# A change to a kernel

A Trainium2 kernel in raw Bass. Each change is traced through the code before it is run; then its result is given, and at the end why.

## The inputs

From the reference program:

~~~python
kernel_name = 'mk_conv_preact_d4_conv_nchw64_r2_d1e8b8'
~~~

The reference program's inputs, by name, type and shape:

~~~text
x: float32 [32, 32, 32, 32]
L0_conv_Wg: float32 [32, 8]
L0_conv_bg: float32 [8]
L0_conv_Wexp: float32 [8, 32, 32, 3, 3]
L0_conv_bexp: float32 [8, 32]
L1_conv_w_route: float32 [4, 32]
L1_conv_b_route: float32 [4]
L1_conv_w_experts: float32 [4, 32, 32, 3, 3]
L2_conv_codebook: float32 [512, 32]
L3_conv_w_grid: float32 [18, 32]
L3_conv_b_grid: float32 [18]
L3_conv_w_conv: float32 [32, 32, 3, 3]
~~~

## The kernel

This version passes the check below. Parts that the changes do not touch are left out, as marked.

~~~python
from contextlib import ExitStack
import numpy as np
import concourse.bass as bass
from concourse import mybir
ALU = mybir.AluOpType
ACT = mybir.ActivationFunctionType
AX = mybir.AxisListType
F32 = mybir.dt.float32
I32 = mybir.dt.int32
U32 = mybir.dt.uint32
BF16 = mybir.dt.bfloat16
F16 = mybir.dt.float16
B, C, H, W = 32, 32, 32, 32
PIX = H * W
IMG = 4
GROUPS = B // IMG
P = IMG * C
PS = 8
NV = H // PS + 1
PATCHES = NV * NV
# ... lines 21 to 23 left out
CUT = PS * WIN + 1
E0 = 8
HALF = 4
ROWN = NV * PS * PS
E1 = 4
G1 = W + 2
TAPS = 9
CODES = 512
CCH = CODES // 128
TILES = PIX // 128
CORN = 4
TROWS = 9 * 128
XP3 = TROWS + G1 + 2
ROW = TAPS * CORN * C
TC = TAPS * C
EPS = 1e-5
AHEAD = 3
STORED_AHEAD = 16 * (IMG + 1)
PARTS = 3
# ... lines 43 to 45 left out
def build(nc, A, out):
    ctx = ExitStack()
    with ctx:
        def sb(name, shape, dt=F32):
            return ctx.enter_context(nc.sbuf_tensor(name, shape, dt))
        def bank(name):
            return ctx.enter_context(nc.psum_tensor(name, [128, 512], F32))
        def sem(name):
            return ctx.enter_context(nc.semaphore(name))
        ident = sb("ident_sb", [128, 128])
        pick = sb("pick_sb", [IMG * E0, 2 * IMG, 128])
        sume = sb("sume_sb", [128, C])
        same = sb("same_sb", [128, 128])
        iota = sb("iota_sb", [128, CODES], F16)
# ... lines 60 to 62 left out
        bexp = sb("bexp_sb", [128, 2])
# ... lines 64 to 68 left out
        cb2 = sb("cb2", [128, CODES])
        negone = sb("negone", [C, 1])
        codes = sb("codes", [128, CCH * C])
        codes_b = sb("codes_b", [128, PARTS, CCH * C], BF16)
        wgrid = sb("wgrid", [128, IMG * 2 * TAPS])
        bgrid = sb("bgrid", [128, 2 * TAPS])
        wc = sb("wc", [128, 3, C])
        xres = sb("xres", [128, PIX])
        xfin = sb("xfin", [128, PIX])
        xlast = sb("xlast", [128, PIX])
# ... lines 79 to 83 left out
        xp0 = sb("xp0", [128, G0 * G0])
        arena = sb("arena", [128, IMG * PATCHES * CUT])
# ... lines 86 to 101 stand in the diff
        yb = blocks[:, NV * ROWN:2 * NV * ROWN]
        xp1 = sb("xp1", [128, G1 * G1])
        sm1 = sb("sm1", [128, 4, E1])
        mix = sb("mix", [128, TC])
        bd1 = sb("bd1", [128, TAPS, 128])
        xn2 = sb("xn2", [128, PIX])
        xs2 = sb("xs2", [128, IMG, 128])
        onehot = sb("onehot", [128, 2, CODES], BF16)
        onehot_t = sb("onehot_t", [128, 2, CODES], BF16)
        ident_b = sb("ident_b", [128, 128], BF16)
        top = sb("top", [128, 2, 8])
        code = sb("code", [128, 2, 8], U32)
        q2 = sb("q2", [128, PIX])
        xp3 = sb("xp3", [128, XP3])
# ... lines 116 to 123 left out
        w_slot = sb("w_slot", [128, TILES, TAPS * CORN])
        ring = sb("ring", [128, TILES, ROW])
        pair = sb("pair", [128, TAPS, 2, C])
        samp = sb("samp", [128, TC])
        samp_t = sb("samp_t", [128, 3, 128])
        fin = sb("fin", [128, PIX])
        P0, P1, P2, P3, P4, P5, PT, PO = [bank(f"bank{n}") for n in range(8)]
        PP = [P0, P1, P2, P3, P4]
        SCORES = [P0, P1, P3, P5]
# ... lines 133 to 135 left out
        loaded = sem("loaded")
        zeroed = sem("zeroed")
        sq_ready = sem("sq_ready")
        norms_ready = sem("norms_ready")
        x_loaded = sem("x_loaded")
        x3_ready = sem("x3_ready")
# ... lines 142 to 147 stand in the diff
        diff_ready = sem("diff_ready")
        exp_ready = sem("exp_ready")
# ... lines 150 to 153 left out
        conv0_done = sem("conv0_done")
        relu_done = sem("relu_done")
        gated = sem("gated")
        sum0_done = sem("sum0_done")
        yc_done = sem("yc_done")
# ... lines 159 to 169 left out
        score_done = sem("score_done")
        onehot_ready = sem("onehot_ready")
        turned = sem("turned")
# ... lines 173 to 185 left out
        tile_ready = sem("tile_ready")
        samp_ready = sem("samp_ready")
        samp_turned = sem("samp_turned")
        samp_sb = sem("samp_sb")
        conv3_done = sem("conv3_done")
        fin_ready = sem("fin_ready")
        stored = sem("stored")
# ... lines 193 to 210 stand in the diff
                (w0[:], A["Wexp"]), (bexp[:], A["bexp"]), (bg[:], A["bg"].partition_broadcast(PATCHES)),
            ):
                sp.dma_start(dst, src).then_inc(loaded, 16)
            sp.wait_ge(zeroed, 1)
            for i in range(IMG):
# ... lines 216 to 227 stand in the diff
                sp.sem_inc(sp_passed, 1)
                sp.dma_start(win_dram.rearrange("i (c n) s -> (i c) (n s)", c=C),
                             win.rearrange("p n s -> p (n s)")).then_inc(win_out, 16)
                sp.wait_ge(win_out, 16 * (g + 1))
                sp.sem_inc(sp_passed, 1)
                sp.wait_ge(tabled[IMG - 1], 16 * g)
                sp.sem_inc(sp_passed, 1)
                for i in range(IMG):
                    for dy in range(3):
                        n = CUT if dy == 2 else CUT - 1
# ... lines 238 to 243 stand in the diff
                    sp.dma_start(y_dram[i].rearrange("(p c) s -> c p s", c=C),
                                 yc[C * i:C * (i + 1), :].rearrange("c (p s) -> c p s", s=PS * PS)
# ... lines 246 to 253 stand in the diff
                    for q in range(CORN):
                        f = (q // 2) * G1 + q % 2
                        sp.dma_start(xs3[C * q:C * (q + 1), i % 2, :],
                                     xp3[C * i:C * (i + 1), f:f + TROWS]).then_inc(xs3_loaded[i % 2], 16)
                def write_table(i):
                    sp.wait_ge(cells_sb, 3 * (IMG * g + i + 1))
                    sp.sem_inc(sp_passed, 1)
                    if not isinstance(g, int):
                        sp.wait_ge(samp_ready, TILES * (IMG * (g - 1) + i + 1))
                        sp.sem_inc(sp_passed, 1)
                    sp.dma_start(table[i].rearrange("(n p) c -> p n c", p=128),
                                 cells.rearrange("p (n c) -> p n c", c=128)).then_inc(tabled[i], 16)
                sp.wait_ge(xn3_ready, g + 1)
                shift(0)
                shift(1)
                for i in range(IMG):
                    write_table(i)
# ... lines 271 to 287 stand in the diff
            def seen(n):
                pool.wait_ge(gathered[n % 2], 16 * TAPS * (TILES * IMG // 2 * g + n // 2 + 1))
                pool.sem_inc(tile_ready, 1)
            with pool.Fori(0, GROUPS) as g:
                for i in range(IMG):
                    pool.wait_ge(tabled[i], 16 * (g + 1))
                    for t in range(TILES):
                        n = TILES * i + t
                        pool.wait_ge(granted, IMG * TILES * g + n + 1)
                        pool.sem_inc(pool_passed, 1)
# ... lines 298 to 306 left out
        def _(act):
            for i in range(IMG):
                r = slice(C * i, C * (i + 1))
                act.dma_start(wmix[r], A["w_mix"]).then_inc(loaded, 16)
                act.dma_start(wroute[r], A["w_route"]).then_inc(loaded, 16)
            act.dma_start(broute[:], A["b_route"].partition_broadcast(128)).then_inc(loaded, 16)
            act.dma_start(cb2[0:C, :], A["codebook_t"]).then_inc(loaded, 16)
            act.dma_start(codes[:].rearrange("p (k c) -> p k c", c=C),
                          A["codebook"].rearrange("(k p) c -> p k c", p=128)).then_inc(loaded, 16)
            act.dma_start(iota_f, A["code_iota"]).then_inc(loaded, 16)
            act.dma_start(bgrid[:], A["b_grid"].partition_broadcast(128)).then_inc(loaded, 16)
# ... lines 318 to 360 stand in the diff
                    n = IMG * (TILES * g + t) + i
                    act.wait_ge(score_done, n - 3 + AHEAD)
                    act.copy(xs2[0:C, i, :], xn2[C * i:C * (i + 1), bass.ds(128 * t, 128)]
                             ).then_inc(staged2, 1)
                def turn(t, i):
                    n = IMG * (TILES * g + t) + i
                    act.wait_ge(turned, n + 1 + AHEAD)
                    act.wait_ge(q_done, n - 1 + AHEAD)
                    act.copy(onehot_t[:, i % 2, :], P2[:, :]).then_inc(turned_sb, 1)
                def codes_out(t):
                    act.wait_ge(q_done, IMG * (TILES * g + t + 1) + AHEAD)
                    act.copy(qx[:, bass.ds(t, 1), :].rearrange("p a c -> p (a c)"), P4[:, 0:128]).then_inc(qx_ready, 1)
                def body(t, first, last):
                    for i in range(IMG):
                        if i == 0:
                            stage(t, IMG - 1)
# ... lines 377 to 386 stand in the diff
                with act.Fori(1, TILES - 1) as t:
# ... lines 388 to 393 stand in the diff
                         xp3[:, 0:G1 * G1].rearrange("p (h w) -> p h w", w=G1)[:, 1:H + 1, 1:W + 1]
                         ).then_inc(flat3_ready, 1)
                def cells_copy(i):
                    for b in range(3):
                        act.wait_ge(cells_t, IMG * g + i + 1)
                        if b == 0:
                            if i > 0:
                                act.wait_ge(tabled[i - 1], 16 * (g + 1))
                            else:
                                act.wait_ge(tabled[IMG - 1], 16 * g)
                        m = 512 if b < 2 else 128
# ... lines 405 to 423 stand in the diff
                for h in range(2):
                    dve.bn_stats(stats[:, h, :], src[:, h * 512:(h + 1) * 512])
# ... lines 426 to 428 left out
                dve.tensor_scalar(ve[:], mv[:, 1:2], EPS, None, ALU.add).then_inc(var_ready, 1)
# ... lines 430 to 437 left out
                dve.drain()
                return dve.tensor_scalar(dst, src if len(dst.shape) == 2 else src.rearrange("p (h w) -> p h w", w=W),
# ... lines 440 to 467 stand in the diff
                dve.drain()
                for v in range(NV):
# ... lines 470 to 477 left out
                dve.tensor_reduce(win[:, :, WIN * WIN].rearrange("p (v h) -> p v h", h=NV),
                                  bass.AP(a.tensor, a.offset, [a.ap[0], [PS * NV, NV], [1, NV], [NV, WIN]]),
                                  AX.X, ALU.add)
# ... lines 481 to 488 stand in the diff
                dve.drain()
                dve.tensor_reduce(mx[:, 0], lg[:, 0], AX.X, ALU.max)
# ... lines 491 to 493 left out
                dve.tensor_tensor(lg[:, 1], lg[:, 0], per_image(mx[:, 0]), ALU.subtract).then_inc(diff_ready, 1)
# ... lines 495 to 506 left out
                dve.tensor_tensor(lg[:, 5], lg[:, 4], per_image(mx[:, 1]), ALU.mult).then_inc(route_ready, 1)
                dve.wait_ge(route_t, g + 1)
                dve.tensor_copy(rt_t[:], P0[0:IMG * E0, 64:64 + PATCHES]).then_inc(route_t_sb, 1)
                dve.wait_ge(route_b, g + 1)
# ... lines 511 to 529 stand in the diff
                    y = yb[:, ROWN * v:ROWN * v + PS * PS * (W // PS)].rearrange("p (h r q) -> p r h q", r=PS, q=PS)
                    dve.tensor_tensor(x, x, y, ALU.add)
# ... lines 532 to 547 left out
                for e in range(1, E1):
                    dve.drain()
                    dve.scalar_tensor_tensor(out=mix[:], in0=wmix[:, e, :], scalar=sm1[:, 0, e:e + 1], in1=mix[:],
                                             op0=ALU.mult, op1=ALU.add)
                dve.drain()
# ... lines 553 to 588 stand in the diff
                    dve.tensor_tensor(q2[:, c], PP[h][:, :], xn2[:, c], ALU.subtract)
                dve.tensor_copy(xlast[P - C:P, :], xfin[P - C:P, :]) if not isinstance(g, int) else None
# ... lines 591 to 593 left out
                dve.tensor_tensor(xfin[:], xres[:], q2[:], ALU.add).then_inc(x3_ready, 1)
                dve.drain()
                dve.wait_ge(xs3_loaded[1], 16 * CORN * IMG // 2 * g)
# ... lines 597 to 599 left out
                ht = TILES // 2
                for h in range(2):
                    for a in range(2):
# ... lines 603 to 610 stand in the diff
                                      grid[:, a:a + 1, :].broadcast_to([128, IMG, TILES * TAPS]), ALU.add)
                dve.drain()
# ... lines 613 to 638 left out
                for q in range(CORN):
                    wy = (far if q // 2 else over)[:, 1]
# ... lines 641 to 687 stand in the diff
            pe.sem_inc(score_done, AHEAD)
            pe.sem_inc(q_done, AHEAD)
            pe.sem_inc(turned, AHEAD)
            pe.sem_inc(samp_turned, AHEAD)
# ... lines 692 to 700 stand in the diff
                    m = pe.matmul(P0[0:PATCHES, E0 * i:E0 * (i + 1)], xs0[2 * C:3 * C, i, :, CUT - 1],
                                  wg[2 * C:3 * C, :], start=True, stop=True)
                m.then_inc(logit_ready, 1)
                pe.wait_ge(route_ready, 2 * g + 1)
                pe.sem_inc(pe_passed, 1)
                pe.transpose(P0[0:IMG * E0, 64:64 + PATCHES], lg[:, 5].rearrange("p i e -> p (i e)"),
                             ident[0:PATCHES, 0:PATCHES]).then_inc(route_t, 1)
# ... lines 708 to 713 left out
                pe.sem_inc(pe_passed, 1)
                def conv(v, i):
                    n = IMG * (NV * g + v) + i
                    pe.wait_ge(relu_done, 2 * (n - 1) + AHEAD)
                    for h in range(2):
                        for dx in range(3):
                            a = xs0[:, i, bass.ds(NV * v, NV), dx:CUT - 1]
                            a = bass.AP(a.tensor, a.offset, [a.ap[0], [CUT, NV], [WIN, PS], [1, PS]])
# ... lines 722 to 747 stand in the diff
                grid1 = xp1[:].rearrange("p (h w) -> p h w", w=G1)
                for h in range(2):
                    for k in range(TAPS):
                        y = H // 2 * h + k // 3
# ... lines 752 to 761 stand in the diff
                    pe.wait_ge(staged2, n + 1)
                    pe.wait_ge(onehot_ready, n - 3 + AHEAD)
                    pe.matmul(SCORES[i][:, :], xs2[:, i, :], cb2[:], start=True, stop=True).then_inc(score_done, 1)
                def turn(t, i):
                    n = IMG * (TILES * g + t) + i
                    pe.wait_ge(onehot_ready, n + 1 + AHEAD)
                    pe.wait_ge(turned_sb, n + AHEAD)
                    for c in range(CCH):
                        m = pe.matmul(P2[:, 128 * c:128 * (c + 1)], onehot[:, i % 2, 128 * c:128 * (c + 1)],
                                      ident_b[:], start=True, stop=True)
                    m.then_inc(turned, 1)
                def pick_code(t, i):
                    n = IMG * (TILES * g + t) + i
                    pe.wait_ge(turned_sb, n + 1 + AHEAD)
                    if i == 0:
                        pe.wait_ge(qx_ready, TILES * g + t)
                    for c in range(CCH):
                        for k in range(PARTS):
                            m = pe.matmul(P4[:, C * i:C * (i + 1)], onehot_t[:, i % 2, 128 * c:128 * (c + 1)],
                                          codes_b[:, k, C * c:C * (c + 1)],
                                          start=(c == 0 and k == 0), stop=(c == CCH - 1 and k == PARTS - 1))
                    m.then_inc(q_done, 1)
# ... lines 784 to 809 stand in the diff
                    n = IMG * 2 * TAPS
# ... lines 811 to 813 left out
                def table_t(i):
                    pe.wait_ge(xs3_loaded[i % 2], 16 * CORN * (IMG // 2 * g + i // 2 + 1))
                    pe.wait_ge(cells_sb, 3 * (IMG * g + i))
                    for c in range(TROWS // 128):
                        m = pe.transpose(PP[2 + c // 4][:, 128 * (c % 4):128 * (c % 4 + 1)],
                                         xs3[:, i % 2, 128 * c:128 * (c + 1)], ident[:])
# ... lines 820 to 832 stand in the diff
                    k = min(128, TC - 128 * r)
# ... lines 834 to 850 stand in the diff
    pick = np.zeros((IMG * E0, 2 * IMG, 128), f)
# ... lines 852 to 900 left out
~~~

## The check

Each version is built for the chip and then run in the instruction-level simulator with its race detector on. The run must end, and the outputs must be finite and agree with the reference within bounds. A version can fail by a data race, a semaphore race, a deadlock, NaN or inf, wrong values, a read of memory that it has not written, or a refusal by the build. The simulator fills memory that was never written with NaN and refuses most reads of bytes that still belong to an earlier tile.

## Change 1, to the kernel above

~~~diff
--- before.py
+++ after.py
@@ -86,16 +86,16 @@
         xs0 = arena[0:3 * C, :].rearrange("p (i n s) -> p i n s", i=IMG, s=CUT)
         xs3 = arena[:, 0:2 * TROWS].rearrange("p (b n) -> p b n", b=2)
         cells = arena[:, 2 * TROWS:3 * TROWS]
-        cbsq = arena[0:C, 0:CODES]
-        iota_f = arena[:, CODES:2 * CODES]
+        cbsq = xlast[0:C, 0:CODES]
+        iota_f = xfin[:, 0:CODES]
+        codes_rest = xfin[:, CODES:CODES + CCH * C]
         qx = arena[:, 0:PIX].rearrange("p (t c) -> p t c", c=128)
-        codes_rest = arena[:, 2 * CODES:2 * CODES + CCH * C]
         rowsum = sb("rowsum", [128, G0, NV])
         lg = sb("lg", [PATCHES, 6, IMG, E0])
         mx = sb("mx", [PATCHES, 3, IMG])
         rt_t = sb("rt_t", [IMG * E0, PATCHES])
         rtb = sb("rtb", [128, 2 * IMG, PATCHES])
-        ex0 = sb("ex0", [128, 2, 2, ROWN])
+        ex0 = sb("ex0", [128, IMG, 2, ROWN])
         blocks = sb("blocks", [128, 2 * NV * ROWN])
         win = blocks[:, 0:PATCHES * WROW].rearrange("p (n s) -> p n s", s=WROW)
         yc = blocks[:, 0:NV * ROWN]
@@ -142,6 +142,7 @@
         var_ready = sem("var_ready")
         sd_ready = sem("sd_ready")
         win_ready = sem("win_ready")
+        prepared = sem("prepared")
         win_out = sem("win_out")
         xs0_loaded = sem("xs0_loaded")
         logit_ready = sem("logit_ready")
@@ -193,18 +194,20 @@
         pe_passed, dve_passed = sem("pe_passed"), sem("dve_passed")
         pool_passed, sp_passed = sem("pool_passed"), sem("sp_passed")
         block = ctx.enter_context(nc.Block())
-        def schedule(eng, front, tile, end):
-            front(0, lambda *a: None, lambda i: None)
+        def schedule(eng, front, image_tiles):
+            front(0, None)
             with eng.Fori(0, GROUPS - 1) as g:
-                front(g + 1, lambda i, t, *a: tile(g, i, t, *a), lambda i: end(g, i))
+                front(g + 1, g)
             for i in range(IMG):
-                tile(GROUPS - 1, i, 0)
-                with eng.Fori(1, TILES) as t:
-                    tile(GROUPS - 1, i, t)
-                end(GROUPS - 1, i)
+                image_tiles(GROUPS - 1, i)
         @block.sync
         def _(sp):
             sp.sem_inc(stored, STORED_AHEAD)
+            def load_x(g):
+                sp.wait_ge(x3_ready, g)
+                sp.dma_start(xres[:], A["x"].rearrange("(g p) n -> g p n", p=P)[bass.ds(g, 1)]
+                             .rearrange("g p n -> (g p) n")).then_inc(x_loaded, 16)
+            load_x(0)
             for dst, src in (
                 (ident[:], A["ident"]), (pick[:], A["pick_expert"]), (sume[:], A["sum_experts"]),
                 (same[:], A["same_image"]), (rank[:], A["first_rank"]), (grid[:], A["grid"]),
@@ -216,12 +219,17 @@
                 r = slice(C * i, C * (i + 1))
                 sp.dma_start(wgrid[r, 2 * TAPS * i:2 * TAPS * (i + 1)], A["w_grid"]).then_inc(loaded, 16)
             sp.dma_start(wg[2 * C:3 * C, :], A["Wg"]).then_inc(loaded, 16)
-            def load_x(g):
-                sp.wait_ge(x3_ready, g)
-                sp.dma_start(xres[:], A["x"].rearrange("(g p) n -> g p n", p=P)[bass.ds(g, 1)]
-                             .rearrange("g p n -> (g p) n")).then_inc(x_loaded, 16)
-            def front(g, tile, end):
-                load_x(g)
+            def store(b, i):
+                if b is None:
+                    return
+                sp.wait_ge(fin_ready, TILES * (IMG * b + i + 1) + AHEAD)
+                sp.wait_ge(stored, 16 * (IMG * b + i) + STORED_AHEAD)
+                rows = A["out"].rearrange("(n p) m -> n p m", p=C)
+                sp.dma_start(rows[bass.ds(IMG * b + i, 1)].rearrange("n p m -> (n p) m"),
+                             fin[C * i:C * (i + 1), :]).then_inc(stored, 16)
+            def front(g, b):
+                if b is not None:
+                    load_x(g)
                 sp.wait_ge(win_ready, g + 1)
                 sp.sem_inc(sp_passed, 1)
                 sp.wait_ge(xs0_loaded, 16 * 3 * IMG * g)
@@ -238,6 +246,7 @@
                         sp.dma_start(xs0[C * dy:C * (dy + 1), i, :, 0:n],
                                      win_dram[i].rearrange("(p c) s -> c p s", c=C)[:, :, dy * WIN:dy * WIN + n]
                                      ).then_inc(xs0_loaded, 16)
+                store(b, 0)
                 sp.wait_ge(yc_done, NV * (g + 1) + AHEAD)
                 sp.wait_ge(y_in, 16 * g)
                 for i in range(IMG):
@@ -246,8 +255,7 @@
                                  ).then_inc(y_out, 16)
                 sp.wait_ge(y_out, 16 * IMG * (g + 1))
                 sp.dma_start(yb[:], y_dram.rearrange("i (c n) s -> (i c) (n s)", c=C)).then_inc(y_in, 16)
-                end(0)
-                end(1)
+                store(b, 1)
                 def shift(i):
                     if i >= 2:
                         sp.wait_ge(cells_t, IMG * g + i - 1)
@@ -271,17 +279,9 @@
                     if i + 2 < IMG:
                         shift(i + 2)
                     if i == 0:
-                        end(2)
-                end(3)
-            def tile(g, i, t):
-                pass
-            def end(g, i):
-                sp.wait_ge(fin_ready, TILES * (IMG * g + i + 1) + AHEAD)
-                sp.wait_ge(stored, 16 * (IMG * g + i) + STORED_AHEAD)
-                rows = A["out"].rearrange("(n p) m -> n p m", p=C)
-                sp.dma_start(rows[bass.ds(IMG * g + i, 1)].rearrange("n p m -> (n p) m"),
-                             fin[C * i:C * (i + 1), :]).then_inc(stored, 16)
-            schedule(sp, front, tile, end)
+                        store(b, 2)
+                store(b, 3)
+            schedule(sp, front, store)
             sp.wait_ge(stored, 16 * B + STORED_AHEAD)
         @block.gpsimd
         def _(pool):
@@ -318,43 +318,47 @@
             for r in range(3):
                 n = min(128, TC - 128 * r)
                 act.dma_start(wc[0:n, r, :], A["w_conv"][128 * r:128 * r + n, :]).then_inc(loaded, 16)
-            act.wait_ge(loaded, LOADS)
             act.sem_inc(relu_done, AHEAD)
             act.sem_inc(turned_sb, AHEAD)
             act.sem_inc(yc_done, AHEAD)
             def root(g, n):
                 act.wait_ge(var_ready, 4 * g + n + 1)
                 act.activation(sd[:], ve[:], ACT.Sqrt).then_inc(sd_ready, 1)
-            def front(g, tile, end):
-                tile(0, 0)
+            def front(g, b):
+                tiles(b, 0, 0, 1)
                 root(g, 0)
-                tile(0, 1)
-                tile(0, 2)
+                if b is None:
+                    act.wait_ge(loaded, LOADS)
+                tiles(b, 0, 1, 6)
                 act.wait_ge(diff_ready, g + 1)
                 act.activation(lg[:, 2], lg[:, 1], ACT.Exp).then_inc(exp_ready, 1)
-                def row(v):
-                    for i in range(IMG):
-                        n = IMG * (NV * g + v) + i
-                        for h in range(2):
-                            act.wait_ge(conv0_done, 2 * n + h + 1)
-                            if h == 0:
-                                act.wait_ge(sum0_done, n - 1 + AHEAD)
-                            act.activation(ex0[:, i % 2, h, :], PP[2 * (i % 2) + h][:, 0:ROWN], ACT.Relu,
-                                           bias=bexp[:, h:h + 1]).then_inc(relu_done, 1)
-                        if i == 1:
-                            tile(0, v + 3)
-                    act.wait_ge(sum0_done, IMG * (NV * g + v + 1) + AHEAD)
-                    act.wait_ge(win_out, 16 * (g + 1))
+                def relu(v, i):
+                    n = IMG * (NV * g + v) + i
+                    for h in range(2):
+                        act.wait_ge(conv0_done, 2 * n + h + 1)
+                        act.activation(ex0[:, i, h, :], PP[2 * (i % 2) + h][:, 0:ROWN], ACT.Relu,
+                                       bias=bexp[:, h:h + 1]).then_inc(relu_done, 1)
+                def sums(v):
+                    act.wait_ge(sum0_done, NV * g + v + 1 + AHEAD)
                     act.copy(yc[:, bass.ds(v * ROWN, ROWN)], P4[:, 0:ROWN]).then_inc(yc_done, 1)
-                with act.Fori(0, NV) as v:
-                    row(v)
-                for t in range(TILES // 2):
-                    tile(1, t)
+                def row(v, i, t):
+                    relu(v, 0)
+                    relu(v, 1)
+                    tiles(b, i, t, t + 1)
+                    relu(v, 2)
+                    tiles(b, i, t + 1, t + 2)
+                    relu(v, 3)
+                row(0, 0, 6)
+                act.wait_ge(win_out, 16 * (g + 1))
+                with act.Fori(1, NV) as v:
+                    sums(v - 1)
+                    row(v, 1, 2 * v - 2)
+                sums(NV - 1)
+                tiles(b, 2, 0, 3)
                 root(g, 1)
                 act.wait_ge(z_ready, g + 1)
                 act.activation(sm1[:, 2, :], sm1[:, 1, :], ACT.Exp, scale=-1.0).then_inc(ez_ready, 1)
-                for t in range(TILES // 2, TILES):
-                    tile(1, t)
+                tiles(b, 2, 3, 7)
                 root(g, 2)
                 act.wait_ge(xn2_ready, g + 1)
                 def stage(t, i):
@@ -377,10 +381,8 @@
                         elif not last:
                             stage(t + 1, i - 1)
                         turn(t, i)
-                        if i == 1:
-                            tile(2, t)
-                            if not first:
-                                codes_out(t - 1)
+                        if i == 1 and not first:
+                            codes_out(t - 1)
                 for i in range(IMG - 1):
                     stage(0, i)
                 body(0, True, False)
@@ -388,6 +390,7 @@
                     body(t, False, False)
                 body(TILES - 1, False, True)
                 codes_out(TILES - 1)
+                tiles(b, 2, 7, 8)
                 root(g, 3)
                 act.wait_ge(xn3_ready, g + 1)
                 act.copy(xn2[:].rearrange("p (h w) -> p h w", w=W),
@@ -405,19 +408,25 @@
                         act.copy(cells[:, 512 * b:512 * b + m], PP[2 + b][:, 0:m]).then_inc(cells_sb, 1)
                 cells_copy(0)
                 cells_copy(1)
-                for t in range(TILES):
-                    tile(3, t)
-                    if t in (2, 5):
-                        cells_copy(2 if t == 2 else 3)
-            def tile(g, i, t):
-                n = TILES * (IMG * g + i) + t
+                tiles(b, 3, 0, 3)
+                cells_copy(2)
+                tiles(b, 3, 3, 6)
+                cells_copy(3)
+                tiles(b, 3, 6, 8)
+            def copy_samples(b, i, t):
+                n = TILES * (IMG * b + i) + t
                 act.wait_ge(samp_turned, n + 1 + AHEAD)
                 act.wait_ge(conv3_done, n + AHEAD)
                 act.copy(samp_t[:, 0:2, :], PT[:, 0:256].rearrange("p (r n) -> p r n", r=2)).then_inc(samp_sb, 1)
                 act.copy(samp_t[0:C, 2, :], PT[0:C, 256:384]).then_inc(samp_sb, 1)
-            def end(g, i):
-                pass
-            schedule(act, front, tile, end)
+            def tiles(b, i, first, end):
+                if b is not None:
+                    for t in range(end - first if isinstance(first, int) else 1):
+                        copy_samples(b, i, first + t)
+            def image_tiles(b, i):
+                with act.Fori(0, TILES) as t:
+                    copy_samples(b, i, t)
+            schedule(act, front, image_tiles)
         @block.vector
         def _(dve):
             def norm(g, n, src, dst):
@@ -440,28 +449,33 @@
                                          mv[:, 0:1], nr[:, 3:4], ALU.subtract, ALU.mult)
             dve.sem_inc(onehot_ready, AHEAD)
             dve.sem_inc(fin_ready, AHEAD)
-            for t in (wgrid[:], xp0[:], xp1[:], xp3[:], bd1[:], xs2[:], cb2[C:2 * C, :], cb2[2 * C:, :]):
-                dve.memset(t, 0.0)
-            dve.drain()
-            dve.memset(xs2[C:C + 1, :, :], 1.0)
-            dve.memset(negone[:], -1.0)
+            dve.memset(wgrid[:], 0.0)
+            dve.memset(xp0[:], 0.0)
             dve.drain()
             dve.sem_inc(zeroed, 1)
-            dve.wait_ge(loaded, LOADS)
-            dve.tensor_copy(iota[:], iota_f)
-            dve.tensor_copy(ident_b[:], ident[:])
-            for k in range(PARTS):
-                dve.tensor_copy(codes_b[:, k, :], codes[:] if k == 0 else codes_rest)
-                dve.drain()
-                if k < PARTS - 1:
-                    dve.tensor_tensor(codes_rest, codes[:] if k == 0 else codes_rest, codes_b[:, k, :], ALU.subtract)
+            def prepare():
+                for t in (xp1[:], xp3[:], bd1[:], xs2[:], cb2[C:2 * C, :], cb2[2 * C:, :]):
+                    dve.memset(t, 0.0)
+                dve.drain()
+                dve.memset(xs2[C:C + 1, :, :], 1.0)
+                dve.memset(negone[:], -1.0)
+                dve.wait_ge(loaded, LOADS)
+                dve.tensor_copy(iota[:], iota_f)
+                dve.tensor_copy(ident_b[:], ident[:])
+                for k in range(PARTS):
+                    dve.tensor_copy(codes_b[:, k, :], codes[:] if k == 0 else codes_rest)
                     dve.drain()
-            dve.tensor_tensor(cbsq, cb2[0:C, :], cb2[0:C, :], ALU.mult).then_inc(sq_ready, 1)
-            dve.wait_ge(norms_ready, 1)
-            dve.tensor_copy(cb2[C:C + 1, :], P0[C:C + 1, :])
-            dve.tensor_scalar(cb2[0:C, :], cb2[0:C, :], 2.0, None, ALU.mult)
-            def front(g, tile, end):
-                tile(0, 0)
+                    if k < PARTS - 1:
+                        dve.tensor_tensor(codes_rest, codes[:] if k == 0 else codes_rest, codes_b[:, k, :],
+                                          ALU.subtract)
+                        dve.drain()
+                dve.tensor_tensor(cbsq, cb2[0:C, :], cb2[0:C, :], ALU.mult).then_inc(sq_ready, 1)
+                dve.wait_ge(norms_ready, 1)
+                dve.tensor_copy(cb2[C:C + 1, :], P0[C:C + 1, :])
+                dve.tensor_scalar(cb2[0:C, :], cb2[0:C, :], 2.0, None, ALU.mult)
+            def front(g, b):
+                clear(b, 0)
+                tiles(b, 0, 0, 1)
                 dve.wait_ge(x_loaded, 16 * (g + 1))
                 grid0 = xp0[:].rearrange("p (h w) -> p h w", w=G0)
                 norm(g, 0, xres[:], grid0[:, 1:H + 1, 1:W + 1])
@@ -481,8 +495,11 @@
                 dve.drain()
                 dve.tensor_scalar(win[:, :, WIN * WIN], win[:, :, WIN * WIN], 1.0 / (WIN * WIN), None, ALU.mult
                                   ).then_inc(win_ready, 1)
-                tile(0, 1)
-                tile(0, 2)
+                if b is None:
+                    prepare()
+                    dve.drain()
+                    dve.sem_inc(prepared, 1)
+                tiles(b, 0, 1, 6)
                 dve.wait_ge(logit_ready, g + 1)
                 dve.tensor_tensor(lg[:, 0], P0[0:PATCHES, 0:IMG * E0].rearrange("p (i e) -> p i e", i=IMG),
                                   bg[:], ALU.add)
@@ -511,19 +528,27 @@
                 dve.tensor_copy(rtb[:], P1[:, 0:2 * IMG * PATCHES].rearrange("p (k n) -> p k n", n=PATCHES)
                                 ).then_inc(route_ready, 1)
                 dve.drain()
-                with dve.Fori(0, NV) as v:
-                    tile(0, v + 3, "samples")
-                    for i in range(IMG):
-                        n = IMG * (NV * g + v) + i
-                        dve.wait_ge(relu_done, 2 * (n + 1) + AHEAD)
-                        e = ex0[:, i % 2].rearrange("p h (n s) -> p h n s", s=PS * PS)
-                        r = rtb[:, 2 * i:2 * i + 2, bass.ds(NV * v, NV)].unsqueeze(3)
-                        dve.tensor_tensor(e, e, r.broadcast_to([128, 2, NV, PS * PS]), ALU.mult
-                                          ).then_inc(gated, 1)
-                    tile(0, v + 3, "sum")
-                end(0)
-                for t in range(TILES // 2):
-                    tile(1, t)
+                def gate(v, i):
+                    n = IMG * (NV * g + v) + i
+                    dve.wait_ge(relu_done, 2 * (n + 1) + AHEAD)
+                    e = ex0[:, i].rearrange("p h (n s) -> p h n s", s=PS * PS)
+                    r = rtb[:, 2 * i:2 * i + 2, bass.ds(NV * v, NV)].unsqueeze(3)
+                    dve.tensor_tensor(e, e, r.broadcast_to([128, 2, NV, PS * PS]), ALU.mult).then_inc(gated, 1)
+                def row(v, i, t):
+                    samples(b, i, t)
+                    gate(v, 0)
+                    gate(v, 1)
+                    samples(b, i, t + 1)
+                    gate(v, 2)
+                    residual(b, i, t)
+                    gate(v, 3)
+                    residual(b, i, t + 1)
+                row(0, 0, 6)
+                clear(b, 1)
+                with dve.Fori(1, NV) as v:
+                    row(v, 1, 2 * v - 2)
+                clear(b, 2)
+                tiles(b, 2, 0, 3)
                 dve.wait_ge(y_in, 16 * (g + 1))
                 for v in range(H // PS):
                     x = xres[:, PS * W * v:PS * W * (v + 1)].rearrange("p (r h q) -> p r h q", r=PS, q=PS)
@@ -553,36 +578,32 @@
                 for i in range(IMG):
                     r = slice(C * i, C * (i + 1))
                     dve.tensor_copy(bd1[r, :, r], mix[r, :].rearrange("p (k o) -> p k o", o=C)).then_inc(bd_ready, 1)
-                for t in range(TILES // 2, TILES):
-                    tile(1, t)
+                tiles(b, 2, 3, 7)
                 for h in range(2):
                     dve.wait_ge(conv1_done, 2 * g + h + 1)
                     x = xres[:, 512 * h:512 * (h + 1)]
                     dve.tensor_tensor(x, x, PP[1 + h][:, :], ALU.add).then_inc(x2_ready, 1)
-                end(1)
                 dve.drain()
                 dve.wait_ge(off_done, g)
                 norm(g, 2, xres[:], xn2[:]).then_inc(xn2_ready, 1)
-                def unit(t, i):
+                def pair_of_units(t, i):
                     n = IMG * (TILES * g + t) + i
-                    dve.wait_ge(score_done, n + 1 + AHEAD)
-                    dve.sem_inc(dve_passed, 1)
-                    dve.max(top[:, i % 2, :], SCORES[i][:, :])
+                    for j in range(2):
+                        dve.wait_ge(score_done, n + j + 1 + AHEAD)
+                        dve.sem_inc(dve_passed, 1)
+                        dve.max(top[:, j, :], SCORES[i + j][:, :])
                     dve.drain()
-                    dve.max_index(code[:, i % 2, :], top[:, i % 2, :], SCORES[i][:, :])
+                    for j in range(2):
+                        dve.max_index(code[:, j, :], top[:, j, :], SCORES[i + j][:, :])
                     dve.drain()
-                    dve.wait_ge(turned, n - 1 + AHEAD)
-                    dve.tensor_scalar(onehot[:, i % 2, :], iota[:], code[:, i % 2, 0:1], None, ALU.is_equal
-                                      ).then_inc(onehot_ready, 1)
-                def units(t):
-                    tile(2, t, "samples")
-                    for i in range(IMG):
-                        unit(t, i)
-                    tile(2, t, "sum")
-                units(0)
-                with dve.Fori(1, TILES) as t:
-                    units(t)
-                end(2)
+                    for j in range(2):
+                        dve.wait_ge(turned, n + j - 1 + AHEAD)
+                        dve.tensor_scalar(onehot[:, j, :], iota[:], code[:, j, 0:1], None, ALU.is_equal
+                                          ).then_inc(onehot_ready, 1)
+                with dve.Fori(0, TILES) as t:
+                    pair_of_units(t, 0)
+                    pair_of_units(t, 2)
+                tiles(b, 2, 7, 8)
                 for h in range(2):
                     c = slice(512 * h, 512 * (h + 1))
                     dve.wait_ge(qx_turned, 2 * g + h + 1)
@@ -603,8 +624,8 @@
                         src = PP[h][:, 0:ht * IMG * 2 * TAPS].rearrange(
                             "p (t i k a) -> p a i t k", t=ht, i=IMG, a=2)[:, a]
                         dst = pos[:, a].rearrange("p i (t k) -> p i t k", k=TAPS)[:, :, ht * h:ht * (h + 1), :]
-                        b = bgrid[:].rearrange("p (k a) -> p a k", a=2)[:, a].unsqueeze(1).unsqueeze(1)
-                        dve.tensor_tensor(dst, src, b.broadcast_to([128, IMG, ht, TAPS]), ALU.add)
+                        bias = bgrid[:].rearrange("p (k a) -> p a k", a=2)[:, a].unsqueeze(1).unsqueeze(1)
+                        dve.tensor_tensor(dst, src, bias.broadcast_to([128, IMG, ht, TAPS]), ALU.add)
                 dve.drain()
                 for a in range(2):
                     dve.tensor_tensor(pos[:, a], pos[:, a],
@@ -641,47 +662,58 @@
                     wx = (far if q % 2 else over)[:, 0]
                     dve.tensor_tensor(wq[:].rearrange("p i t (k q) -> p (i t k) q", q=CORN)[:, :, q], wx, wy, ALU.mult)
                 dve.drain()
-                if isinstance(g, int):
+                if b is None:
                     for t in range(TILES):
                         stage_slot(0, t)
-                for t in range(TILES):
-                    tile(3, t)
-                end(3)
+                clear(b, 3)
+                tiles(b, 3, 0, TILES)
             def stage_slot(i, t):
                 dve.tensor_copy(w_slot[:, bass.ds(t, 1), :], wq[:, i, bass.ds(t, 1), :])
                 dve.tensor_scalar(idx_slot[:, bass.ds(t, 1), :], idx[:, i, bass.ds(t, 1), :], float(G1 + 1), None,
                                   ALU.add).then_inc(granted, 1)
-            def residual(g, i, t):
-                dve.wait_ge(conv3_done, TILES * (IMG * g + i) + t + 1 + AHEAD)
-                src = xlast if i == IMG - 1 and not isinstance(g, int) else xfin
+            def clear(b, i):
+                if b is not None:
+                    dve.wait_ge(stored, 16 * (IMG * (b - 1) + i + 1) + STORED_AHEAD)
+                    dve.sem_inc(dve_passed, 1)
+            def residual(b, i, t):
+                if b is None:
+                    return
+                dve.wait_ge(conv3_done, TILES * (IMG * b + i) + t + 1 + AHEAD)
+                src = xlast if i == IMG - 1 and not isinstance(b, int) else xfin
                 r = slice(C * i, C * (i + 1))
                 dve.tensor_tensor(fin[r, bass.ds(128 * t, 128)], src[r, bass.ds(128 * t, 128)], PO[r, 0:128],
                                   ALU.add).then_inc(fin_ready, 1)
-            def tile(g, i, t, part="both"):
-                if part != "sum":
-                    n = TILES * (IMG * g + i) + t
-                    dve.wait_ge(tile_ready, n + 1)
-                    s = ring[:, bass.ds(t, 1), :].rearrange("p a (n c) -> p (a n) c", c=C)
-                    w = w_slot[:, bass.ds(t, 1), :].rearrange("p a n -> p (a n)").unsqueeze(2)
-                    dve.tensor_tensor(s, s, w.broadcast_to([128, TAPS * CORN, C]), ALU.mult)
-                    dve.drain()
-                    s = ring[:, bass.ds(t, 1), :].rearrange("p a (k y n) -> p (a k) y n", k=TAPS, y=2)
-                    dve.tensor_tensor(pair[:].rearrange("p k x c -> p k (x c)"), s[:, :, 0], s[:, :, 1], ALU.add)
-                    dve.drain()
-                    if not (isinstance(g, int) and i == IMG - 1):
-                        stage_slot((i + 1) % IMG, t)
-                    dve.wait_ge(samp_turned, n + AHEAD)
-                    dve.tensor_tensor(samp[:].rearrange("p (k c) -> p k c", c=C), pair[:, :, 0], pair[:, :, 1],
-                                      ALU.add).then_inc(samp_ready, 1)
-                if part != "samples":
-                    if isinstance(t, int) and t == 0:
-                        dve.wait_ge(stored, 16 * (IMG * (g - 1) + i + 1) + STORED_AHEAD)
-                        dve.sem_inc(dve_passed, 1)
-                    else:
-                        residual(g, i, t - 1)
-            def end(g, i):
-                residual(g, i, TILES - 1)
-            schedule(dve, front, tile, end)
+            def samples(b, i, t):
+                if b is None:
+                    return
+                n = TILES * (IMG * b + i) + t
+                dve.wait_ge(tile_ready, n + 1)
+                s = ring[:, bass.ds(t, 1), :].rearrange("p a (n c) -> p (a n) c", c=C)
+                w = w_slot[:, bass.ds(t, 1), :].rearrange("p a n -> p (a n)").unsqueeze(2)
+                dve.tensor_tensor(s, s, w.broadcast_to([128, TAPS * CORN, C]), ALU.mult)
+                dve.drain()
+                s = ring[:, bass.ds(t, 1), :].rearrange("p a (k y n) -> p (a k) y n", k=TAPS, y=2)
+                dve.tensor_tensor(pair[:].rearrange("p k x c -> p k (x c)"), s[:, :, 0], s[:, :, 1], ALU.add)
+                dve.drain()
+                if not (isinstance(b, int) and i == IMG - 1):
+                    stage_slot((i + 1) % IMG, t)
+                dve.wait_ge(samp_turned, n + AHEAD)
+                dve.tensor_tensor(samp[:].rearrange("p (k c) -> p k c", c=C), pair[:, :, 0], pair[:, :, 1],
+                                  ALU.add).then_inc(samp_ready, 1)
+            def tiles(b, i, first, end):
+                for t in range(first, end):
+                    samples(b, i, t)
+                    if t > first:
+                        residual(b, i, t - 1)
+                residual(b, i, end - 1)
+            def image_tiles(b, i):
+                clear(b, i)
+                samples(b, i, 0)
+                with dve.Fori(1, TILES) as t:
+                    samples(b, i, t)
+                    residual(b, i, t - 1)
+                residual(b, i, TILES - 1)
+            schedule(dve, front, image_tiles)
         @block.tensor
         def _(pe):
             pe.sem_inc(sum0_done, AHEAD)
@@ -692,9 +724,12 @@
             pe.sem_inc(conv3_done, AHEAD)
             pe.wait_ge(sq_ready, 1)
             pe.matmul(P0[C:C + 1, :], negone[:], cbsq, start=True, stop=True).then_inc(norms_ready, 1)
-            def front(g, tile, end):
-                for t in range(3):
-                    tile(0, t)
+            def front(g, b):
+                tiles(b, 0, 0, 1)
+                tiles(b, 0, 1, 6)
+                if b is None:
+                    pe.wait_ge(prepared, 1)
+                    pe.sem_inc(pe_passed, 1)
                 pe.wait_ge(xs0_loaded, 16 * 3 * IMG * (g + 1))
                 pe.sem_inc(pe_passed, 1)
                 for i in range(IMG):
@@ -722,26 +757,30 @@
                             m = pe.matmul(PP[2 * (i % 2) + h][:, 0:ROWN], w0[:, dx, h, :], a,
                                           start=(dx == 0), stop=(dx == 2))
                         m.then_inc(conv0_done, 1)
-                def add_up(v, i):
-                    n = IMG * (NV * g + v) + i
-                    pe.wait_ge(gated, n + 1)
-                    if i == 0:
-                        pe.wait_ge(yc_done, NV * g + v + AHEAD)
+                def add_up(v):
+                    pe.wait_ge(gated, IMG * (NV * g + v + 1))
+                    pe.wait_ge(yc_done, NV * g + v + AHEAD)
                     for h in range(2):
-                        m = pe.matmul(P4[C * i:C * (i + 1), 0:ROWN], sume[:], ex0[:, i % 2, h, :],
-                                      start=(h == 0), stop=(h == 1))
+                        for i in range(IMG):
+                            m = pe.matmul(P4[C * i:C * (i + 1), 0:ROWN], sume[:], ex0[:, i, h, :],
+                                          start=(h == 0), stop=(h == 1))
                     m.then_inc(sum0_done, 1)
-                with pe.Fori(0, NV) as v:
-                    for i in range(IMG):
-                        conv(v, i)
-                        if i:
-                            add_up(v, i - 1)
-                        if i == 1:
-                            tile(0, v + 3)
-                    add_up(v, IMG - 1)
-                end(0)
-                for t in range(TILES // 2):
-                    tile(1, t)
+                def row(v, i, t):
+                    conv(v, 0)
+                    if not isinstance(v, int):
+                        add_up(v - 1)
+                    conv(v, 1)
+                    turn_samples(b, i, t)
+                    conv(v, 2)
+                    convolve(b, i, t)
+                    turn_samples(b, i, t + 1)
+                    conv(v, 3)
+                    convolve(b, i, t + 1)
+                row(0, 0, 6)
+                with pe.Fori(1, NV) as v:
+                    row(v, 1, 2 * v - 2)
+                add_up(NV - 1)
+                tiles(b, 2, 0, 3)
                 pe.wait_ge(pooled, g + 1)
                 pe.matmul(P0[:, 0:E1], same[:], sm1[:, 3, :], start=True, stop=True).then_inc(rlog_ready, 1)
                 pe.wait_ge(bd_ready, IMG * (g + 1))
@@ -752,10 +791,13 @@
                         m = pe.matmul(PP[1 + h][:, :], bd1[:, k, :], grid1[:, y:y + H // 2, k % 3:k % 3 + W],
                                       start=(k == 0), stop=(k == TAPS - 1))
                         if k == TAPS // 2:
-                            tile(1, TILES // 2 + 2 * h)
+                            if h:
+                                convolve(b, 2, 4)
+                            turn_samples(b, 2, 3 + 2 * h)
                     m.then_inc(conv1_done, 1)
-                    tile(1, TILES // 2 + 2 * h + 1)
-                end(1)
+                    convolve(b, 2, 3 + 2 * h)
+                    turn_samples(b, 2, 4 + 2 * h)
+                convolve(b, 2, 6)
                 pe.wait_ge(x2_ready, 2 * (g + 1))
                 def scores(t, i):
                     n = IMG * (TILES * g + t) + i
@@ -784,26 +826,23 @@
                 def body(t, first):
                     for i in range(IMG):
                         scores(t, i)
-                        if i >= 2 or not first:
-                            turn(t if i >= 2 else t - 1, (i - 2) % IMG)
-                        if i >= 3 or not first:
-                            pick_code(t if i >= 3 else t - 1, (i - 3) % IMG)
-                        if i == 1:
-                            tile(2, t)
+                        if i == 3 or not first:
+                            turn(t if i == 3 else t - 1, (i - 3) % IMG)
+                        if not first:
+                            pick_code(t - 1, i)
                 body(0, True)
                 with pe.Fori(1, TILES) as t:
                     body(t, False)
-                turn(TILES - 1, IMG - 2)
-                pick_code(TILES - 1, IMG - 3)
-                turn(TILES - 1, IMG - 1)
-                pick_code(TILES - 1, IMG - 2)
-                pick_code(TILES - 1, IMG - 1)
+                for i in range(IMG):
+                    if i < IMG - 1:
+                        turn(TILES - 1, i + 1)
+                    pick_code(TILES - 1, i)
                 pe.wait_ge(qx_ready, TILES * (g + 1))
                 for t in range(TILES):
                     m = pe.transpose(PP[t // 4][:, 128 * (t % 4):128 * (t % 4 + 1)], qx[:, t, :], ident[:])
                     if t % 4 == 3:
                         m.then_inc(qx_turned, 1)
-                end(2)
+                tiles(b, 2, 7, 8)
                 pe.wait_ge(flat3_ready, g + 1)
                 ht = TILES // 2
                 for t in range(TILES):
@@ -820,13 +859,15 @@
                     m.then_inc(cells_t, 1)
                 table_t(0)
                 table_t(1)
-                for t in range(TILES):
-                    tile(3, t)
-                    if t in (2, 5):
-                        table_t(2 if t == 2 else 3)
-                end(3)
-            def convolve(g, i, t):
-                n = TILES * (IMG * g + i) + t
+                tiles(b, 3, 0, 3)
+                table_t(2)
+                tiles(b, 3, 3, 6)
+                table_t(3)
+                tiles(b, 3, 6, 8)
+            def convolve(b, i, t):
+                if b is None:
+                    return
+                n = TILES * (IMG * b + i) + t
                 pe.wait_ge(samp_sb, 2 * (n + 1))
                 pe.wait_ge(fin_ready, n + AHEAD)
                 for r in range(3):
@@ -834,17 +875,27 @@
                     m = pe.matmul(PO[C * i:C * (i + 1), 0:128], wc[0:k, r, :], samp_t[0:k, r, :],
                                   start=(r == 0), stop=(r == 2))
                 m.then_inc(conv3_done, 1)
-            def tile(g, i, t):
-                if not (isinstance(t, int) and t == 0):
-                    convolve(g, i, t - 1)
-                pe.wait_ge(samp_ready, TILES * (IMG * g + i) + t + 1)
+            def turn_samples(b, i, t):
+                if b is None:
+                    return
+                pe.wait_ge(samp_ready, TILES * (IMG * b + i) + t + 1)
                 for r in range(3):
                     k = min(128, TC - 128 * r)
                     m = pe.transpose(PT[0:k, 128 * r:128 * (r + 1)], samp[:, 128 * r:128 * r + k], ident[:])
                 m.then_inc(samp_turned, 1)
-            def end(g, i):
-                convolve(g, i, TILES - 1)
-            schedule(pe, front, tile, end)
+            def tiles(b, i, first, end):
+                for t in range(first, end):
+                    if t > first:
+                        convolve(b, i, t - 1)
+                    turn_samples(b, i, t)
+                convolve(b, i, end - 1)
+            def image_tiles(b, i):
+                turn_samples(b, i, 0)
+                with pe.Fori(1, TILES) as t:
+                    convolve(b, i, t - 1)
+                    turn_samples(b, i, t)
+                convolve(b, i, TILES - 1)
+            schedule(pe, front, image_tiles)
 LOADS = 16 * (10 + IMG + 2 * IMG + 5 + 3)
 def constants():
     f = np.float32
~~~

### Trace

1. The hunks, in order.
   - Buffers: `cbsq` moves to `xlast[0:32, 0:512]`. `iota_f` moves to `xfin[:, 0:512]` and `codes_rest` to `xfin[:, 512:640]`. `ex0` goes from 2 to IMG=4 slots.
   - A semaphore `prepared` is new. `schedule` now passes `front(g, b)`, and `image_tiles` handles the last group.
   - SP: `load_x(0)` comes first; `store(b, i)` sits at four places.
   - ACT: the `loaded` wait moves after `root(0, 0)`. `relu` and `sums` are new, `row` is rewritten, and `tiles` has new places.
   - DVE: setup becomes `prepare()` after `win_ready`. `gate`, `row`, `pair_of_units`, `clear`, `samples` and `residual` are new or split out.
   - PE: waits `prepared`, has `add_up(v)` once per row in P4, and a new turn/pick order in P2 and P4.

2. Space: NV=5, ROWN=320, so `ex0` grows from 5120 to 10240 bytes per partition. Several allocations are left out, so the total cannot be formed. The moved views fit: 512+128=640 of 1024 columns. `xfin` and `xlast` are allocated before them and are F32.

3. Who else touches `xfin` and `xlast` early? The ACT queue loads `iota_f` at the start, and `prepare` reads it after `loaded` reaches LOADS. The first other write is `dve.tensor_tensor(xfin[:], xres[:], q2[:], ...)`, later on DVE in the same front. The `xlast` copy is skipped for g=0 and uses partitions 96..127, while `cbsq` uses 0..31. PE reads `cbsq` after `sq_ready`, and DVE waits `norms_ready`. Closed.

4. Can startup lock up or read unloaded constants? ACT does `root(0,0)` before waiting `loaded`; `load_x(0)` has threshold 0. DVE clears `xp0`, drains, incs `zeroed`, normalises and incs `win_ready`, then prepares. The shown norm lines hold no wait and raise `var_ready` for ACT's root; the rest of norm is left out. PE waits `sq_ready`, writes P0[32], then waits `prepared`, which follows DVE's P0 copy and a drain. The logits therefore overwrite P0 only after that read. `w0`, `wg`, `codes_b` and `ident_b` are covered by the same wait, and `bexp` by ACT's own `loaded` wait. `xp1`, `xp3` and `bd1` are zeroed before DVE's later writes; ACT writes `xs2` only after `xn2_ready`.

5. Tile coverage for batch b. Image 0 gets 0, then 1..5, then `row(0, 0, 6)` gives 6,7. Image 1: v=1..4 with t=2v-2 gives (0,1), (2,3), (4,5), (6,7). Image 2 gets 0..2, 3..6, 7. Image 3 gets 0..7, with table copies after 3 and 6 on both PE and ACT. DVE, PE and ACT agree on every range. ACT's `range(end - first ...)` gives one trip for a register `first`, matching its calls of width one.

6. Is `ex0[i]` overwritten before the sum reads it? The per-unit `sum0_done` wait is gone. `relu(v,0)` now follows `sums(v-1)`, which waits `sum0_done` ≥ 5g+v+3, the increment of `add_up(v-1)`. For v=1, g=0 this is 4: three initial plus one. Across groups `sums(NV-1)` does the same. The increment sits on the last of eight matmuls, and the Trainium skill's tensor engine page says matmuls complete in program order. Closed by the wait in `sums`.

7. P4 groups: `for h` is now outside `for i`, so four accumulations are open at once, in partitions 0, 32, 64 and 96 of one bank. The skill's PSUM page puts the cleared bits at bank × 32-partition quadrant, so each start clears only its own quadrant. `add_up(v)` waits `gated` 4(5g+v+1), so all four gates are done, and `yc_done` 5g+v+3, so the previous copy is out. `win_out` is waited once per front before the first `yc` write, which suffices because `win` is written once per front.

8. Row deadlock? A middle trip has these orders:
   - PE: conv0, add_up(v-1), conv1, turn t, conv2, convolve t, turn t+1, conv3, convolve t+1.
   - ACT: sums(v-1), relu0, relu1, copy t, relu2, copy t+1, relu3.
   - DVE: samples t, gate0, gate1, samples t+1, gate2, residual t, gate3, residual t+1.
   
   conv0 needs relu(v-1,2). add_up needs gate(v-1,3), which DVE issues before waiting for residual t+1. samples t+1 needs turn t, which needs only conv1 ahead of it. convolve t needs ACT's copy t, behind relu1. copy t+1 needs convolve t and turn t+1. conv3 needs relu1, relu3 needs conv3, and convolve t+1 needs residual t, behind gate2 and relu2. Every edge points backward. In row 0 `add_up` is skipped; row 4 is summed by `add_up(NV-1)` against `sums(NV-1)`.

9. Can PT be rewritten while ACT copies it? `turn_samples` waits only `samp_ready`, so a convolve of the preceding tile must stand before it. In `row` it does. Around conv1 the order is turn 3, convolve 3, turn 4, convolve 4, turn 5, convolve 5, turn 6, convolve 6. `tiles` and `image_tiles` also keep it. `convolve` waits `samp_sb` 2(n+1), after both copies of that tile. PO is guarded by `fin_ready` n+3.

10. Code search, pair version. `onehot(t,2)` waits turned(t,0) and `onehot(t,3)` waits turned(t,1).
   - In body 0 PE scores units 0..3, then turns 0. DVE's first pair needs scores 0 and 1 only. Its second pair needs scores 2,3 and turn 0; onehot 3 needs turn 1, at the start of body 1 after score 4, which needs onehot 0.
   - In body 1 PE does score 4, turn 1, pick 0, score 5, turn 2, pick 1, score 6, turn 3, pick 2, score 7, turn 4, pick 3. Turn 4 needs onehot 4, from scores 4,5 and turn 2. 
   - ACT stages unit 4 before its turn 1. Its turn n needs pick n-2, issued after PE's turn n-1 and before turn n.
   - ACT's `codes_out(0)` comes after its turn 5 and needs pick 3; PE's pick 4 stands after turn 5 and waits for it. 
   - The tail turns 29,30,31 and picks 28..31.
   
   No cycle. The onehot slot is reused only after turned n-2. The drain before `max_index`, and the one after it, cover `top` and `code`.

11. Slots and outputs. `samples(b,2,7)` stages image 3 before `wq` is recomputed; image 3 stages image 0 from the new `wq` after a drain. Grants stay eight tiles ahead, starting from the eight staged when b is None. The pool tail is left out, but its printed `granted` and `tabled` waits are met in the same order. `residual(b,2,7)` reads the old `xfin` before its rewrite, and image 3 then reads `xlast`. `clear(b,i)` waits for the previous store of that image: at b=0, i=0 the threshold is 32 against an initial 80. The SP stores come after the xs0 loads and before or after y work, so neither `row(0)` nor the y sums wait on a later SP instruction.

12. Does the name `b` get shadowed? `cells_copy` uses `for b` inside its own function, and DVE's `b` for the grid bias is renamed. Closed for the printed lines.

13. Weighing: no fault follows from the printed lines. The riskiest new access is `relu` into `ex0[:, i]` without its old per-unit wait, closed by `sums(v)` waiting `sum0_done`. What remains is the unformed SBUF total with 5120 bytes more, and the left-out norm and pool lines. The forecast is a pass.

Verdict before the run: it passes the check (chance of passing: 85 in 100).

### Result

The version passed the check.

## Why change 1 passed

A near version failed with a data race:

~~~text
RaceCondition: Single-core race (core 0)
WRITE(arena) without proper synchronization with prior op READ(arena) which is DVE instruction #28, but this WRITE is only synchronized with DVE instructions through #19. The current op is SDMA packets on HWDGE queue of SP (qSPDynamicHW) engines 0,1,2,3,4,5,6,7,8,9,10,11,12,13,14,15 (#16 on engine 0).
Prior Instruction I-2430 : DVE TensorCopy wait:S[loaded]>=480 out=[dt.float16@iota_sb_set:[[512, 128], [1, 512]]] in=[dt.float32@arena_set+512:[[8100, 128], [1, 512]]] 
[cut]
~~~

From that version to this one:

~~~diff
--- before.py
+++ after.py
@@ -87,8 +87,8 @@
         xs3 = arena[:, 0:2 * TROWS].rearrange("p (b n) -> p b n", b=2)
         cells = arena[:, 2 * TROWS:3 * TROWS]
-        cbsq = arena[0:C, 0:CODES]
-        iota_f = arena[:, CODES:2 * CODES]
+        cbsq = xlast[0:C, 0:CODES]
+        iota_f = xfin[:, 0:CODES]
+        codes_rest = xfin[:, CODES:CODES + CCH * C]
         qx = arena[:, 0:PIX].rearrange("p (t c) -> p t c", c=128)
-        codes_rest = arena[:, 2 * CODES:2 * CODES + CCH * C]
         rowsum = sb("rowsum", [128, G0, NV])
         lg = sb("lg", [PATCHES, 6, IMG, E0])
~~~

The easiest break is the late setup. `prepare()` now runs after DVE issues `.then_inc(win_ready, 1)`. SP's `sp.wait_ge(win_ready, g + 1)` then leads to the `xs0` loads into `arena`. Their other printed waits (`xs0_loaded`, `win_out`, `tabled`) are met in group 0 without any later DVE work, so nothing orders them behind `prepare()`.

Before change 1 the scratch in `arena` was safe, because DVE finished setup before the front that raised `win_ready`. Now `iota_f = xfin[:, 0:CODES]`, `codes_rest = xfin[:, CODES:CODES + CCH * C]` and `cbsq = xlast[0:C, 0:CODES]` keep it away from those loads. The next writes of `xfin` come later on DVE. The `xlast` copy is skipped in group 0, and PE's read of `cbsq` is closed by `norms_ready`.

The near version kept the views in `arena`. Its message names the read `iota_sb` from `arena_set+512`, DVE #28, against an SP queue write ordered only through DVE #19. The write is likely an `xs0` load and #19 likely the `win_ready` increment; the message names neither. `cbsq` and `codes_rest` stood under the same exposure (not run). The deciding rule, that a write needs ordering after an earlier read, comes from the message.

On a chip. No chip run of this version is shown, and a pass in the simulator leaves that open.

The trace in hindsight. The forecast was right. Step 3 decided it: it names the printed writers of `xfin` and `xlast` outside `prepare()` itself and shows that none of them disturbs the new scratch in group 0. It does not say why the views had to leave `arena`, and step 13 ranks `ex0` as the riskiest access instead, so the central hazard was closed without being named. Recounted: `sums(v-1)` waits 5g+v+3, the first `clear` threshold is 32 against 80, and the score units and turns of step 10 agree with the code. The result settles the doubts on the SBUF total of step 2, the left-out norm lines of step 4 and the left-out pool tail of step 11, for the build and the simulator only.

To carry over. When setup work moves behind a semaphore increment that it used to precede, list the scratch it reads and writes, and check that no DMA released by that increment writes the same buffer.
